# A change to a kernel

A Trainium2 kernel in raw Bass. Each change is traced through the code before it is run; then its result is given, and at the end why.

## The inputs

From the reference program:

~~~python
kernel_name = 'mk_perceiver_d1_seqx_r4_5c6122'
~~~

The reference program's inputs, by name, type and shape:

~~~text
x: float32 [8, 64, 256]
ctx_1024: float32 [8, 1601, 256]
L0_xattn_Wq: float32 [256, 256]
L0_xattn_bq: float32 [256]
L0_xattn_Wk: float32 [256, 256]
L0_xattn_bk: float32 [256]
L0_xattn_Wv: float32 [256, 256]
L0_xattn_bv: float32 [256]
L0_xattn_Wo: float32 [256, 256]
L0_xattn_bo: float32 [256]
L0_attn_key: float32 [4, 512, 256]
L0_attn_value: float32 [4, 512, 256]
L0_attn_in_proj_weight: float32 [768, 256]
L0_attn_out_proj_weight: float32 [256, 256]
L0_ffn_Wg: float32 [256, 8]
L0_ffn_bg: float32 [8]
L0_ffn_W1: float32 [8, 256, 1024]
L0_ffn_b1: float32 [8, 1024]
L0_ffn_W2: float32 [8, 1024, 256]
L0_ffn_b2: float32 [8, 256]
~~~

## The kernel

This version passes the check below. Parts that the changes do not touch are left out, as marked.

~~~python
from contextlib import ExitStack
import concourse.bass as bass
from concourse import mybir
F32 = mybir.dt.float32
F32R = mybir.dt.float32r
BF16 = mybir.dt.bfloat16
ACT = mybir.ActivationFunctionType
ALU = mybir.AluOpType
AX = mybir.AxisListType
P = 128
B, Q, D = 8, 64, 256
S = 1601
H, DK = 16, 16
DC = D // P
HG = P // DK
G = H // HG
PAIRS = HG // 2
TOK = B * Q
TT = TOK // P
KT = -(-S // P)
ROWS = [min(P, S - P * k) for k in range(KT)]
CW = 402
# ... lines 23 to 33 stand in the diff
SCALE = 0.25
FAR = -1e30
# ... lines 36 to 59 stand in the diff
            15: ["o0"], 16: ["o1"], 19: ["y2"], 21: ["xt2"], 22: ["router"], 24: ["gt"], 25: ["b2"]}
CHAIN_AT_LAST = {2: ["y1"], 4: ["xt1"], 5: ["qk", "v"], 7: ["s0"], 8: ["st00", "st01"], 10: ["s1"],
# ... lines 62 to 65 left out
SPLIT_W_AT = [5, 6, 7, 8, 9, 10, 11, 12]
# ... lines 67 to 72 stand in the diff
        chain = chain or {}
        self.chain = chain
        self.after_shift = after_shift
        self.before = before
        self.at = {}
        self.ahead = {}
# ... lines 79 to 87 left out
    def counts(self, n):
        a = sum(self.by_act[:n])
        return n, a, n - a
# ... lines 91 to 94 left out
    def wait_read_act(self, eng, by_act, kind):
        n = next(n for s in range(STEPS) for n, k, _ in self.at[s] if k == kind)
        eng.wait_ge(by_act, self.before[1] + self.counts(n + 1)[1])
    def wait_shift(self, eng, by_act, bi):
        if bi == 0:
            eng.wait_ge(by_act, self.before[1] - self.after_shift)
# ... lines 101 to 106 stand in the diff
                eng.wait_ge(by_act, self.before[1])
                eng.wait_ge(by_dve, self.before[2])
# ... lines 109 to 114 left out
def alternate(a, b):
    row = []
    while a or b:
        row += a[:1] + b[:1]
# ... lines 119 to 134 stand in the diff
    prologue = Units((0, 0, 0), 0, None, False)
# ... lines 136 to 142 stand in the diff
        order += [kind for kind, _ in row]
    prologue.by_act = [k in READ_BY_ACT for k in order]
    first = Units(prologue.total(), 2, None, after_shift=0)
# ... lines 146 to 149 left out
    last = Units(add(start, middle_total, TT - 2), 1, CHAIN_AT_LAST)
    tail = Units(add(last.before, last.total()), 0, CHAIN_ALONE, False)
    return prologue, first, middle, last, tail
PROLOGUE, FIRST, MIDDLE, LAST, TAIL = runs()
def perceiver_kernel(nc, x, ctx_t, w_t, wg_t, biases, bo_row, bg_row, w1, b1, w2, b2, eye, masks, causal, out):
    stack = ExitStack()
    with stack:
        def sem(name):
            return stack.enter_context(nc.semaphore(name))
        def sb(name, shape, dt=F32, where=stack):
            return where.enter_context(nc.sbuf_tensor(name, shape, dt))
        ident = sb("ident", [P, P])
        ones_bf = sb("ones_bf", [P, P], BF16)
        ident_bf = sb("ident_bf", [P, P], BF16)
        ones_f = sb("ones_f", [P, P])
        zero = sb("zero", [P, 1])
# ... lines 166 to 171 stand in the diff
        bg_sb = sb("bg_sb", [1, E])
# ... lines 173 to 179 left out
        w_sb = sb("w_sb", [P, 6, DC, D])
# ... lines 181 to 199 left out
        probs2 = sb("probs2", [P, G * 512])
# ... lines 201 to 210 left out
        attn = ExitStack()
        with attn:
            wk_hi = sb("wk_hi", [P, DC, D], F32R, attn)
# ... lines 214 to 243 stand in the diff
            w_hi_0 = sb("w_hi_0", [P, 2, DC * HID], F32R, moe)
# ... lines 245 to 249 left out
            shift2_alone = sb("shift2_alone", [P, G * PAIRS, P], BF16, moe)
            raw_sb = [raw_0, sb("raw_1", [P, 2, DC * HID], F32, moe)]
# ... lines 252 to 265 stand in the diff
        weights_in = sem("weights_in")
        x_in = sem("x_in")
        ctx_in = [sem(f"ctx_in{i}") for i in range(2)]
        consts_made = sem("consts_made")
        exponent_made = sem("exponent_made")
        kv_weights_split = sem("kv_weights_split")
# ... lines 272 to 274 left out
        xt_psum = sem("xt_psum")
# ... lines 276 to 287 stand in the diff
        ctx_lo_done = sem("ctx_lo_done")
        filled = sem("filled")
# ... lines 290 to 299 stand in the diff
        pv_done = sem("pv_done")
        summed = sem("summed")
        denom_done = sem("denom_done")
# ... lines 303 to 326 left out
        def is_first(b):
            return isinstance(b, int) and b == 0
# ... lines 329 to 341 left out
        def _(sp):
            sp.dma_start(x_all[:, :, :], x).then_inc(x_in, 16)
            def load(b, c):
                if not (is_first(b) and c < 2):
# ... lines 346 to 373 stand in the diff
            sp.dma_start(bias_sb[:, :, :], biases).then_inc(consts_in, 16)
            load(0, 1)
# ... lines 376 to 422 stand in the diff
                for i in range(2):
                    sp.wait_ge(w_split, (2 * p + i - 1) * 2 * PIECES)
# ... lines 425 to 429 left out
        def _(pool):
# ... lines 431 to 436 left out
            pool.dma_start(w_sb[:, 1:6], w_t[:, 1:6]).then_inc(weights_in, 16)
            pool.wait_ge(exponent_made, 1)
            def inverse_root(n, width=1):
# ... lines 440 to 471 stand in the diff
                        inverse_root(2 * t + 1)
# ... lines 473 to 479 left out
        def _(act):
            def split_hi(b, c):
# ... lines 482 to 494 stand in the diff
                src = bank[:, UNIT + n % RING, :]
# ... lines 496 to 512 stand in the diff
                elif kind == "qk":
                    nc.scalar.activation(k2_t[:, :, :], src[:, G * P:2 * G * P].rearrange("p (g n) -> p g n", g=G),
# ... lines 515 to 534 left out
                elif kind == "gt":
                    nc.scalar.activation(gates_t[:, :], src[0:E, 0:P], ACT.Copy).then_inc(read_act, 1)
            def step(units, s, t, b, parity):
                for late in (False, True):
# ... lines 539 to 546 stand in the diff
                step(PROLOGUE, k, 0, 0, 0)
# ... lines 548 to 550 left out
            act.wait_ge(consts_made, CONSTS_MADE)
            act.wait_ge(xt_psum, 1)
            nc.scalar.activation(xn_all_t[:, :, :], bank[:, 0:DC, :], ACT.Copy).then_inc(xt_ready, 1)
# ... lines 554 to 563 stand in the diff
                w, part = divmod(j, PIECES)
# ... lines 565 to 575 left out
            def tile(t, units, more):
                for s in range(STEPS):
                    bi, k = divmod(s, KT)
                    b = 2 * t + bi
                    n = b * KT + k
                    if k == SHIFT_AT:
                        for m, kind, u in units.at[s][:units.ahead[s]]:
                            unit(units, m, kind, u, t - 1, b + 1, (bi + 1) % 2)
                    act.wait_ge(scores_done, n + 1)
                    if not (is_first(b) and k < 2):
# ... lines 586 to 592 stand in the diff
                        split_w(0, 32, SPLIT_W_AT.index(k))
                    if k in SPLIT_AT and (more == 2 or more > bi and SPLIT_AT[k][0] == 1):
                        split_hi(b + SPLIT_AT[k][0], SPLIT_AT[k][1])
# ... lines 596 to 620 left out
        def _(dve):
            links = [0, 0]
            def link(ins):
                links[0] += 1
                ins.then_inc(dve_step, 1)
                dve.wait_ge(dve_step, links[1] + links[0])
# ... lines 627 to 648 left out
            def on_diagonal(dst, values, done):
                nc.vector.tensor_tensor(dst, ident[:, :].unsqueeze(1).broadcast_to([P, G * PAIRS, P]),
                                        values.unsqueeze(2).broadcast_to([P, G * PAIRS, P]), ALU.mult).then_inc(done, 1)
            def spread_own_queries(bi, dst):
                nc.vector.tensor_tensor(
# ... lines 654 to 669 stand in the diff
                    nc.vector.tensor_reduce(row_max[:, :], src[:, 0:E], AX.X, ALU.max, negate=True)\
# ... lines 671 to 675 left out
                if kind in READ_BY_ACT or kind == "K":
# ... lines 677 to 684 stand in the diff
                    nc.vector.tensor_tensor(x1[:, :], src[:, 0:D], x_tile if kind == "y1" else x1[:, :],
                                            ALU.add).then_inc(read_dve, 1)
# ... lines 687 to 748 left out
            for w, hi, lo in ((0, wk_hi, wk_lo), (1, wv_hi, wv_lo)):
                link(nc.vector.tensor_copy(hi[:, :, :], w_raw[:, w]))
                nc.vector.tensor_tensor(lo[:, :, :], w_raw[:, w], hi[:, :, :].bitcast(F32),
                                        ALU.subtract).then_inc(kv_weights_split, 1)
            for t in range(TT):
# ... lines 754 to 766 stand in the diff
            def prepare(k):
                for b, c in FIRST_SPLIT.get(k, []):
                    split_lo(b, c)
                if k == FIRST_STEPS - 1:
# ... lines 771 to 788 stand in the diff
            nc.vector.tensor_copy(causal_bf[:, :], causal_sb[:, :])
# ... lines 790 to 800 left out
            def tile(t, units, more, chain):
                for s in range(STEPS):
                    bi, k = divmod(s, KT)
# ... lines 804 to 809 stand in the diff
                        own_heads(bank[:, O, :], o_read, b)
                    if k == SHIFT_AT - 1 and more > bi:
                        n = max(n for j in range(s) for n, kind, _ in units.at[j] if kind == "M")
# ... lines 813 to 823 stand in the diff
                        split_lo(b + SPLIT_AT[k - 1][0], SPLIT_AT[k - 1][1])
                    if more == bi == 1 and k in SPLIT_W_AT:
                        split_w(0, SPLIT_W_AT.index(k), SPLIT_W_AT.index(k))
# ... lines 827 to 838 left out
            def gated_sum(e, first, last, at):
                for t in range(first, last):
                    ins = nc.vector.scalar_tensor_tensor(
                        out=x_all[:, t, :], in0=bank[:, at + t // 2, (t % 2) * D:(t % 2) * D + D],
                        scalar=gates[:, t, bass.ds(e, 1)], in1=x_all[:, t, :], op0=ALU.mult, op1=ALU.add)
                ins.then_inc(y_taken, 1)
            def split_h(c, n, width, wait):
# ... lines 846 to 849 left out
                nc.vector.tensor_tensor(h_lo[:, c % 4, 0:width], h_raw[:, c % 2, 0:width],
# ... lines 851 to 857 stand in the diff
                chain_between(TAIL, s, TT - 1)
                if s in FIRST_EXPERT_AT:
                    c = FIRST_EXPERT_AT.index(s)
# ... lines 861 to 867 stand in the diff
                    half = is_first(p) and i == 0
# ... lines 869 to 887 left out
        def _(pe):
            def split_product(dst, pairs, start=True, stop=True, **more):
                n = 0
                for (a_hi, a_lo), (b_hi, b_lo) in pairs:
                    for lhs, rhs in ((a_hi, b_hi), (a_hi, b_lo), (a_lo, b_hi)):
                        n += 1
# ... lines 894 to 906 stand in the diff
                return ins
            def unit(units, n, kind, u, t, b, parity):
                dst = bank[:, UNIT + n % RING, :]
                units.wait_free(pe, read_act, read_dve, n)
                if kind == "K":
# ... lines 912 to 914 left out
                    ins = split_product(dst[:, 0:CW], [((wk_hi[:, d, cols], wk_lo[:, d, cols]),
                                                        (ctx_hi[:, d, keys], ctx_lo[:, d, keys])) for d in range(DC)])
# ... lines 917 to 923 stand in the diff
                    keys = slice(u * P, u * P + ROWS[u])
                    if kind == "V":
                        c = next(c for c in range(NC) if EDGE[c + 1] >= keys.stop)
                        pe.wait_ge(ctx_lo_done, b * NC + c + 1)
# ... lines 928 to 941 stand in the diff
                        nc.tensor.matmul(dst[:, 0:D], o_t[:, g, :], w_sb[:, 1, g, :], start=(g == 0), stop=False)
# ... lines 943 to 981 left out
                elif kind in ("o0", "o1"):
                    bi = int(kind[1])
                    rows = slice(bi * Q, bi * Q + Q)
# ... lines 985 to 992 stand in the diff
                        ins = nc.tensor.matmul(dst[:, 0:D], o2_t[:, g, :], w_sb[:, 5, g, :], start=(g == 0),
# ... lines 994 to 1005 left out
                elif kind == "b2":
                    units.wait_read_act(pe, read_act, "gt")
                    ins = nc.tensor.matmul(dst[:, 0:D], gates_t[:, :], b2_sb[:, :], start=True, stop=True)
# ... lines 1009 to 1028 stand in the diff
                buf = (KT * bi + k) % 2
                pe.wait_ge(exp_done, n + 1)
                if k == 0 and not is_first(b):
# ... lines 1032 to 1042 stand in the diff
            pe.wait_ge(consts_in, CONST_DMAS * 16)
            pe.wait_ge(consts_made, CONSTS_MADE)
# ... lines 1045 to 1049 left out
            pe.wait_ge(kv_weights_split, 2)
            prepare(0)
            pe.wait_ge(weights_in, 48)
# ... lines 1053 to 1059 stand in the diff
                ins = nc.tensor.matmul(bank[0:1, O, 0:D], bias_sb[:, 2, c:c + 1], w_sb[:, 1, c, :], start=(c == 0),
                                       stop=(c == DC - 1))
            ins.then_inc(bo_psum, 1)
            for k in range(1, FIRST_STEPS):
                prepare(k)
            def tile(t, units):
                for s in range(STEPS):
                    bi, k = divmod(s, KT)
                    b = 2 * t + bi
                    if k == 2:
                        weigh(b, bi, 0)
                    for n, kind, u in units.at[s][:units.ahead[s]]:
                        unit(units, n, kind, u, t - 1, b + 1, (bi + 1) % 2)
                    scores(units, b, bi, k)
                    if k == 1 and not is_first(b):
                        denominators(b - 1)
                    for n, kind, u in units.at[s][units.ahead[s]:]:
                        if kind not in AFTER_WEIGHING:
                            unit(units, n, kind, u, t - 1, b + 1, (bi + 1) % 2)
                    if k == 0 and not is_first(b):
                        weigh(b - 1, (bi + 1) % 2, KT - 1)
                    if k >= 2:
                        weigh(b, bi, k - 1)
# ... lines 1083 to 1089 stand in the diff
                tile(t, MIDDLE(t))
# ... lines 1091 to 1099 left out
            def output(i, c, n, at, first, last):
                pe.wait_ge(h_split, n + 1)
                cols = slice(c * D, c * D + D)
                for t in range(first, last):
                    toks = slice((t - first) * P, (t - first) * P + P)
                    ins = split_product(bank[:, at + t // 2, (t % 2) * D:(t % 2) * D + D],
                                        [((h_hi[:, c % 4, toks], h_lo[:, c % 4, toks]),
                                          (w_hi[i][:, 1, cols], w_lo[i][:, 1, cols]))],
                                        start=(c == 0 and t % 2 == 0), stop=(c == HC - 1), skip_group_check=True)
                ins.then_inc(y_chunk, 1)
            for s in range(STEPS):
                for n, kind, u in TAIL.at[s]:
                    unit(TAIL, n, kind, u, TT - 1, B, 0)
                if s in FIRST_EXPERT_AT:
                    c = FIRST_EXPERT_AT.index(s)
                    if c == 0:
                        pe.wait_ge(w_split, 2 * PIECES)
                        pe.wait_ge(tile_done, HALF)
                    if c >= 2:
# ... lines 1119 to 1127 stand in the diff
            def experts(p):
# ... lines 1129 to 1152 left out
def kernel(**a):
# ... lines 1154 to 1165 left out
    row = np.arange(P)
    head = (row[:, None] // DK == np.arange(HG)[None]).astype(np.float32)
    parity = (row[:, None] // DK % 2 == np.arange(2)[None]).astype(np.float32)
# ... lines 1169 to 1181 left out
    for name, v in arrays.items():
        v = np.ascontiguousarray(v)
        feeds["in_" + name] = v
        args.append(nc.dram_tensor("in_" + name, v.shape, mybir.dt.from_np(v.dtype), kind="ExternalInput").ap())
# ... lines 1186 to 1189 left out
~~~

## The check

Each version is built for the chip and then run in the instruction-level simulator with its race detector on. The run must end, and the outputs must be finite and agree with the reference within bounds. A version can fail by a data race, a semaphore race, a deadlock, NaN or inf, wrong values, a read of memory that it has not written, or a refusal by the build. The simulator fills memory that was never written with NaN and refuses most reads of bytes that still belong to an earlier tile.

## Change 1, to the kernel above

~~~diff
--- before.py
+++ after.py
@@ -23,11 +23,9 @@
 CH = [0, 400, 800, S - CW]
 NC = len(CH)
 EDGE = [0] + [c + CW for c in CH]
-HALVES = [(0, EDGE[NC // 2]), (EDGE[NC // 2], S)]
-PARTS = 3
-K_STACK = [(0, 3), (0, 2), (0, 1)]
-Q_STACK = [0, 0, 0, 1, 1, 2]
-STACK = len(Q_STACK) * DK
+ROW_TILES = 2
+RT = P // ROW_TILES
+RH = HG // ROW_TILES
 E, HID = 8, 1024
 HC = HID // P
 EPS = 1e-5
@@ -36,24 +34,24 @@
 STEPS = 2 * KT
 CONST_DMAS, LATE_DMAS = 2, 6
 CONSTS_MADE = 4
-RING = 3
+RING = 5
 TILE_LINKS = 23
 K_UNITS = G * NC
 PIECES = 4
 PIECE = DC * HID // PIECES
-K_AT = {0: [0, 1], 1: [2, 3], 2: [4, 5], 4: [6, 7]}
+K_AT = {k: [k] for k in range(K_UNITS)}
 V_AT = {2: [0, 1]} | {k: [k - 1] for k in range(3, KT)}
-M_COUNT = {2: 3, 3: 4, 4: 4, 5: 4, 6: 4, 7: 4, 8: 3, 9: 3, 10: 3}
-M_AT = {k: range(sum(n for j, n in M_COUNT.items() if j < k), sum(n for j, n in M_COUNT.items() if j <= k))
-        for k in M_COUNT}
+def in_order(counts):
+    return {k: range(sum(n for j, n in counts.items() if j < k), sum(n for j, n in counts.items() if j <= k))
+            for k in counts}
+M_PAIRS = K_UNITS * PAIRS // ROW_TILES
+M_AT = in_order({1: 2, 2: 1, 3: 2, 4: 1, 5: 2, 6: 2, 7: 1, 8: 2, 9: 2, 10: 1})
 SPLIT_AT = {2: (1, 3), 6: (2, 0), 8: (2, 1), 10: (2, 2)}
 FIRST_K = {0: [0, 1], 1: [2, 3], 2: [4, 5], 3: [6, 7]}
-FIRST_V = {2: [0], 3: [1], 4: [2], 5: [3, 4], 6: [5, 6], 7: [7, 8], 8: [9], 9: [10], 10: [11]}
-FIRST_M = {2: range(0, 3), 3: range(3, 6), 4: range(6, 10), 5: range(10, 14), 6: range(14, 18), 7: range(18, 22),
-           8: range(22, 26), 9: range(26, 29), 10: range(29, 32)}
-FIRST_SPLIT = {0: [(0, 0), (0, 1)], 1: [(0, 2)], 2: [(0, 3)], 6: [(1, 0)], 8: [(1, 1)], 9: [(1, 2)]}
-FIRST_STEPS = 12
-LOAD_AT = [1, 4, 8, 10]
+FIRST_V = {1: [0], 2: [1], 3: [2, 3], 4: [4, 5], 5: [6, 7], 6: [8, 9], 7: [10], 8: [11]}
+FIRST_M = in_order({1: 2, 2: 2, 3: 3, 4: 3, 5: 2, 6: 2, 7: 2})
+FIRST_SPLIT = {0: [(0, 0), (0, 1)], 1: [(0, 2)], 2: [(0, 3)], 5: [(1, 0)], 7: [(1, 1)], 8: [(1, 2)]}
+FIRST_STEPS = 9
 SHIFT_AT = KT - 1
 LAST_V_AT = 1
 CHAIN_AT = {3: ["y1"], 5: ["xt1"], 6: ["qk", "v"], 8: ["s0"], 10: ["st00", "st01"], 12: ["s1"], 13: ["st10", "st11"],
@@ -67,6 +65,8 @@
 FIRST_EXPERT_AT = [1, 2, 4, 7, 8, 10, 11, 12]
 HALF = TT // 2
 AFTER_WEIGHING = {"V", "VL"}
+def both_tiles(pairs):
+    return [("M", ROW_TILES * u + r) for u in pairs for r in range(ROW_TILES)]
 READ_BY_ACT = {"v", "V", "VL", "X", "xt1", "qk", "st00", "st01", "st10", "st11", "xt2", "router", "gt"}
 class Units:
     def __init__(self, before, batch_after, chain, own=True, after_shift=len(V_AT[SHIFT_AT])):
@@ -101,6 +101,12 @@
         else:
             n = max(n for s in range(KT) for n, kind, _ in self.at[s] if kind == "X")
             eng.wait_ge(by_act, self.before[1] + self.counts(n + 1)[1])
+    def wait_keys(self, eng, by_dve, bi):
+        if bi == 0:
+            eng.wait_ge(by_dve, self.before[2])
+        else:
+            n = max(n for s in range(KT) for n, kind, _ in self.at[s] if kind == "K")
+            eng.wait_ge(by_dve, self.before[2] + self.counts(n + 1)[2])
     def wait_free(self, eng, by_act, by_dve, n):
         if n < RING:
             if n == 0 and not (isinstance(self.before[1], int) and self.before[1] == 0):
@@ -119,16 +125,22 @@
         a, b = a[1:], b[1:]
     return row
 def step_units(k, own, following, chain):
-    m = [("M", u) for u in M_AT.get(k, [])] if following else []
+    m = both_tiles(M_AT.get(k, [])) if following else []
     if following and k == SHIFT_AT:
         m = [("X", g) for g in range(G)]
     others = [("K", u) for u in K_AT.get(k, [])] if following else []
     others += [(c, 0) for c in chain]
-    row = m[:2] + alternate(others, m[2:])
-    ahead = len(m[:2])
+    row = m + others
+    ahead = len(m[:ROW_TILES])
     row += [("VL", KT - 1)] if own and k == LAST_V_AT else []
     row += [("V", u) for u in V_AT.get(k, [])] if following else []
     return ahead, row
+def unit_of_max(u):
+    c, rest = divmod(u, G * PAIRS)
+    g, rest = divmod(rest, PAIRS)
+    i, r = divmod(rest, ROW_TILES)
+    width = EDGE[c + 1] - EDGE[c]
+    return c, g, r * (PAIRS // ROW_TILES) + i, width + width % 2
 def add(a, b, times=1):
     return tuple(x + times * y for x, y in zip(a, b))
 def runs():
@@ -136,7 +148,8 @@
     order = []
     for s in range(FIRST_STEPS):
         others = [("K", u) for u in FIRST_K.get(s, [])] + [("V", u) for u in FIRST_V.get(s, [])]
-        row = alternate(others, [("M", u) for u in FIRST_M.get(s, [])])
+        row = alternate([[o] for o in others], [both_tiles([u]) for u in FIRST_M.get(s, [])])
+        row = [u for part in row for u in part]
         if s == FIRST_STEPS - 1:
             row = [("X", g) for g in range(G)]
         prologue.at[s] = [(len(order) + i, *r) for i, r in enumerate(row)]
@@ -166,6 +179,7 @@
         neg_half = sb("neg_half", [P, TT])
         unused = sb("unused", [P, 1])
         mask_sb = sb("mask_sb", [P, HG + 2])
+        row_mask = sb("row_mask", [P, RH])
         bias_sb = sb("bias_sb", [P, 3, DC])
         bo_sb = sb("bo_sb", [1, D])
         bo_all = sb("bo_all", [1, D])
@@ -214,30 +228,27 @@
             wk_lo = sb("wk_lo", [P, DC, D], F32R, attn)
             wv_hi = sb("wv_hi", [P, DC, D], F32R, attn)
             wv_lo = sb("wv_lo", [P, DC, D], F32R, attn)
-            q_hi = sb("q_hi", [P, B, G, Q], BF16, attn)
+            q_hi = sb("q_hi", [P, B, G, Q], F32R, attn)
+            q_lo = sb("q_lo", [P, B, G, Q], F32R, attn)
             ctx_hi = sb("ctx_hi", [P, DC, S], F32R, attn)
             ctx_lo = sb("ctx_lo", [P, DC, S], F32R, attn)
             ctx_raw = sb("ctx_raw", [P, 2, DC, CW], F32, attn)
-            k_parts = [sb(f"k_parts{i}", [P, PARTS, G, hi - lo], BF16, attn) for i, (lo, hi) in enumerate(HALVES)]
-            k_rest = sb("k_rest", [P, 2, CW], F32, attn)
+            k_hi, k_lo = [], []
+            for i in range(2):
+                k_hi.append(sb(f"k_hi{i}", [P, G, S], F32R, attn))
+                k_lo.append(sb(f"k_lo{i}", [P, G, S], F32R, attn))
             v_sb = sb("v_sb", [P, KT * D], F32, attn)
             probs = sb("probs", [P, 2, G * 512], F32, attn)
             prob_sum = sb("prob_sum", [P, G * 512], F32, attn)
-            qbd = sb("qbd", [P, G, HG, Q], BF16, attn)
-            q_stack = sb("q_stack", [STACK + 1, 2, HG, G, Q], BF16, attn)
+            qbd_hi = sb("qbd_hi", [P, 2, G, RH, Q], F32R, attn)
+            qbd_lo = sb("qbd_lo", [P, 2, G, RH, Q], F32R, attn)
             maxes = sb("maxes", [P, G * PAIRS, NC], F32, attn)
             neg_max = sb("neg_max", [P, G * PAIRS], F32, attn)
             shift = sb("shift", [P, G * PAIRS, P], BF16, attn)
-            pro = ExitStack()
-            with pro:
-                w_raw = sb("w_raw", [P, 2, DC, D], F32, pro)
-                xn_all = sb("xn_all", [P, TT, D], F32, pro)
-                xn_all_t = sb("xn_all_t", [P, DC, TOK], F32, pro)
-                q_rest = sb("q_rest", [P, B, G, Q], F32, pro)
-                q_mid = sb("q_mid", [P, B, G, Q], BF16, pro)
-                q_lo = sb("q_lo", [P, B, G, Q], BF16, pro)
-            SHARED = -(-5 * TOK * G * 4 // (S * 2))
-            k_stack = sb("k_stack", [STACK + 1, HG * G, S], BF16, attn)
+            shift_rows = sb("shift_rows", [P, 2, G, 512], BF16, attn)
+            w_raw = sb("w_raw", [P, 2, DC, D], F32, attn)
+            xn_all = sb("xn_all", [P, TT, D], F32, attn)
+            xn_all_t = sb("xn_all_t", [P, DC, TOK], F32, attn)
         moe = ExitStack()
         with moe:
             raw_0 = sb("raw_0", [P, 2, DC * HID], F32, moe)
@@ -252,14 +263,7 @@
             w_hi = [w_hi_0, sb("w_hi_1", [P, 2, DC * HID], F32R, moe)]
             w_lo = [w_lo_0, sb("w_lo_1", [P, 2, DC * HID], F32R, moe)]
         bank = stack.enter_context(nc.psum_tensor("bank", [P, 8, 512], F32))
-        UNIT, O = 4, 7
-        def key_part(part, c, g):
-            i = c * 2 // NC
-            lo = HALVES[i][0]
-            return k_parts[i][:, part, g, EDGE[c] - lo:EDGE[c + 1] - lo]
-        q_dram = nc.dram_tensor("q_dram", (STACK, HG, B, G * Q), BF16, kind="Internal").ap()
-        k_dram = [nc.dram_tensor(f"k_dram{i}", (PARTS, DK, HG, G, hi - lo), BF16, kind="Internal").ap()
-                  for i, (lo, hi) in enumerate(HALVES)]
+        UNIT, O = ROW_TILES, 7
         consts_in = sem("consts_in")
         late_in = sem("late_in")
         kv_weights_in = sem("kv_weights_in")
@@ -276,12 +280,7 @@
         xt_ready = sem("xt_ready")
         q_psum = sem("q_psum")
         q_hi_done = sem("q_hi_done")
-        q_rest_done = sem("q_rest_done")
-        q_mid_done = sem("q_mid_done")
         q_split = sem("q_split")
-        q_saved = sem("q_saved")
-        q_stacked = sem("q_stacked")
-        ones_row = sem("ones_row")
         bo_psum = sem("bo_psum")
         qbd_ready = sem("qbd_ready")
         ctx_hi_done = sem("ctx_hi_done")
@@ -290,10 +289,6 @@
         read_act = sem("read_act")
         read_dve = sem("read_dve")
         k_hi_done = sem("k_hi_done")
-        k_mid_done = sem("k_mid_done")
-        k_lo_done = sem("k_lo_done")
-        k_saved = [sem(f"k_saved{i}") for i in range(2)]
-        k_stacked = [sem(f"k_stacked{i}") for i in range(2)]
         shift_ready = sem("shift_ready")
         scores_done = sem("scores_done")
         exp_done = sem("exp_done")
@@ -346,28 +341,9 @@
                     sp.wait_ge(ctx_lo_done, b * NC + c - 1)
                 sp.dma_start(ctx_raw[:, c % 2, :, 0:EDGE[c + 1] - EDGE[c]],
                              ctx_t[b, :, :, EDGE[c]:EDGE[c + 1]]).then_inc(ctx_in[c % 2], 16)
-            def save_keys(b, i):
-                sp.wait_ge(k_lo_done, b * K_UNITS + (i + 1) * K_UNITS // 2)
-                if not is_first(b):
-                    sp.wait_ge(k_stacked[i], b * 16 * len(K_STACK))
-                for part in range(PARTS):
-                    sp.dma_start(k_dram[i][part].rearrange("i h g k -> h i (g k)"),
-                                 k_parts[i][:, part].rearrange("p g k -> p (g k)")).then_inc(k_saved[i], 16)
-            def stack_keys(b, i):
-                sp.wait_ge(k_saved[i], (b + 1) * 16 * PARTS)
-                rows = k_dram[i].rearrange("r i h g k -> (r i) (h g) k")
-                lo, hi = HALVES[i]
-                at = 0
-                for first, last in K_STACK:
-                    sp.dma_start(k_stack[at:at + (last - first) * DK, :, lo:hi],
-                                 rows[first * DK:last * DK]).then_inc(k_stacked[i], 16)
-                    at += (last - first) * DK
             def load_expert(e, i):
                 sp.dma_start(raw_sb[i][:, 0], w1[e]).then_inc(w_in[i], 16)
                 sp.dma_start(raw_sb[i][:, 1], w2[e]).then_inc(w_in[i], 16)
-            def stack_queries(b, parity):
-                sp.dma_start(q_stack[0:STACK, parity].rearrange("p h g q -> p h (g q)"),
-                             q_dram[:, :, bass.ds(b, 1), :].rearrange("p h b q -> p h (b q)")).then_inc(q_stacked, 16)
             sp.dma_start(w_raw[:, :, :, :], w_t[:, 6:8]).then_inc(kv_weights_in, 16)
             sp.dma_start(ident[:, :], eye).then_inc(consts_in, 16)
             load(0, 0)
@@ -376,47 +352,16 @@
             for dst, src in ((bo_sb[:, :], bo_row), (bg_sb[:, :], bg_row), (wg_sb[:, :, :], wg_t),
                              (b1_sb[:, :, :], b1), (b2_sb[:, :], b2), (causal_sb[:, :], causal)):
                 sp.dma_start(dst, src).then_inc(late_in, 16)
-            load(0, 2)
-            load(0, 3)
-            sp.wait_ge(q_split, 1)
-            for r, part in enumerate(Q_STACK):
-                sp.dma_start(q_dram[r * DK:(r + 1) * DK].rearrange("i h b q -> h i (b q)"),
-                             (q_hi, q_mid, q_lo)[part][:, :, :, :].rearrange("p b g q -> p (b g q)")).then_inc(q_saved, 16)
-            sp.wait_ge(q_saved, 16 * len(Q_STACK))
-            stack_queries(0, 0)
-            load(1, 0)
-            load(1, 1)
-            save_keys(0, 0)
-            save_keys(0, 1)
-            load(1, 2)
-            stack_keys(0, 0)
-            load(1, 3)
-            def tile(t, more):
-                for s in range(STEPS):
-                    bi, k = divmod(s, KT)
-                    b = 2 * t + bi
-                    if k == 0:
-                        if not is_first(b):
-                            sp.wait_ge(scores_done, b * KT)
-                        stack_keys(b, 1)
-                        if more > bi:
-                            stack_queries(b + 1, (bi + 1) % 2)
-                    elif k == LAST_V_AT + 1 and more == bi == 1:
-                        sp.wait_ge(scores_done, b * KT + k + 1)
-                        load_expert(0, 0)
-                    elif k == 2 and more > bi:
-                        save_keys(b + 1, 0)
-                    elif k == 5 and more > bi:
-                        save_keys(b + 1, 1)
-                    elif k == 7 and more > bi:
-                        sp.wait_ge(scores_done, b * KT + -(-HALVES[0][1] // P))
-                        stack_keys(b + 1, 0)
-                    if k in LOAD_AT and more == 2:
-                        load(b + 2, LOAD_AT.index(k))
-            tile(0, 2)
-            with sp.Fori(1, TT - 1) as t:
-                tile(t, 2)
-            tile(TT - 1, 1)
+            for c in range(2, NC):
+                load(0, c)
+            for c in range(NC):
+                load(1, c)
+            with sp.Fori(1, TT) as t:
+                for bi in range(2):
+                    for c in range(NC):
+                        load(2 * t + bi, c)
+            sp.wait_ge(scores_done, (B - 1) * KT + LAST_V_AT + 2)
+            load_expert(0, 0)
             sp.wait_ge(denom_done, B)
             load_expert(1, 1)
             with sp.Fori(1, E // 2) as p:
@@ -440,32 +385,15 @@
                 pool.wait_ge(stats_ready, n)
                 nc.gpsimd.tensor_tensor(rstd[:, 0:width], var_eps[:, 0:width], neg_half[:, 0:width],
                                         ALU.pow).then_inc(rstd_ready, 1)
-            def spread_queries(b):
-                nc.gpsimd.tensor_tensor(
-                    qbd[:, :, :, :],
-                    q_hi[:, bass.ds(b, 1)].rearrange("p b g q -> p (b g) q").unsqueeze(2).broadcast_to([P, G, HG, Q]),
-                    mask_sb[:, 0:HG].unsqueeze(1).unsqueeze(3).broadcast_to([P, G, HG, Q]),
-                    ALU.mult).then_inc(qbd_ready, 1)
             inverse_root(1, TT)
+            pool.wait_ge(consts_made, CONSTS_MADE)
             pool.wait_ge(rstd_ready, 1)
-            nc.gpsimd.memset(k_stack[STACK:STACK + 1, SHARED:, :], 1.0).then_inc(ones_row, 1)
-            pool.wait_ge(consts_made, CONSTS_MADE)
-            pool.wait_ge(weights_in, 48)
-            pool.wait_ge(q_hi_done, G)
-            pool.wait_ge(ones_row, 1)
-            spread_queries(0)
-            pool.wait_ge(qbd_ready, 1)
-            pool.wait_ge(kv_weights_split, 2)
-            pool.wait_ge(q_saved, 16 * len(Q_STACK))
-            nc.gpsimd.memset(k_stack[STACK:STACK + 1, 0:SHARED, :], 1.0).then_inc(ones_row, 1)
             def tile(t, more, chain):
                 for s in range(STEPS):
                     bi, k = divmod(s, KT)
                     b = 2 * t + bi
                     if not more == bi == 1:
                         sum_probabilities(nc.gpsimd, pool, b, k, s)
-                    if k == 0 and more > bi:
-                        spread_queries(b + 1)
                     if "y1" in chain.get(s, []):
                         inverse_root(2 * t)
                     if "y2" in chain.get(s, []):
@@ -482,13 +410,6 @@
                 act.wait_ge(ctx_in[c % 2], 16 * (2 * b + c // 2 + 1))
                 nc.scalar.activation(ctx_hi[:, :, EDGE[c]:EDGE[c + 1]], ctx_raw[:, c % 2, :, 0:EDGE[c + 1] - EDGE[c]],
                                      ACT.Copy).then_inc(ctx_hi_done, 1)
-            def middle_parts(units, s, b):
-                for n, kind, u in units.at[s]:
-                    if kind == "K":
-                        c, g = divmod(u, G)
-                        act.wait_ge(read_dve, units.before[2] + units.counts(n + 1)[2])
-                        nc.scalar.activation(key_part(1, c, g), k_rest[:, u % 2, 0:EDGE[c + 1] - EDGE[c]],
-                                             ACT.Copy).then_inc(k_mid_done, 1)
             def unit(units, n, kind, u, t, b, parity):
                 if kind == "M" or kind in ("y1", "s0", "s1", "o0", "o1", "y2", "b2"):
                     return
@@ -496,17 +417,14 @@
                 units.wait_filled(act, filled, n)
                 if kind == "K":
                     c, g = divmod(u, G)
-                    if not is_first(b) and u % (K_UNITS // 2) == 0:
-                        act.wait_ge(k_saved[2 * u // K_UNITS], b * 16 * PARTS)
-                    nc.scalar.activation(key_part(0, c, g), src[:, EDGE[c] - CH[c]:CW],
+                    nc.scalar.activation(k_hi[parity][:, g, EDGE[c]:EDGE[c + 1]], src[:, EDGE[c] - CH[c]:CW],
                                          ACT.Identity, bias=bias_sb[:, 1, g:g + 1]).then_inc(k_hi_done, 1)
                 elif kind in ("V", "VL"):
                     nc.scalar.activation(v_sb[0:ROWS[u], u * D:u * D + D], src[0:ROWS[u], 0:D],
                                          ACT.Copy).then_inc(read_act, 1)
                 elif kind == "X":
-                    nc.scalar.activation(q_stack[STACK:STACK + 1, parity, :, u, :],
-                                         src[STACK:STACK + 1, :].rearrange("p (h q) -> p h q", h=HG),
-                                         ACT.Copy).then_inc(read_act, 1)
+                    nc.scalar.activation(shift_rows[:, parity, u, :], src, ACT.Copy,
+                                         scale=1.0 / RT).then_inc(read_act, 1)
                 elif kind == "xt1":
                     nc.scalar.activation(xn_t[:, :, :].rearrange("p c n -> p (c n)"), src[:, 0:D],
                                          ACT.Copy).then_inc(read_act, 1)
@@ -539,8 +457,6 @@
                     for n, kind, u in units.at[s]:
                         if (kind in AFTER_WEIGHING) == late and not (kind == "X" and units is not PROLOGUE):
                             unit(units, n, kind, u, t, b, parity)
-                    if not late:
-                        middle_parts(units, s, b)
             def prepare(k):
                 for b, c in FIRST_SPLIT.get(k, []) if k else []:
                     split_hi(b, c)
@@ -554,10 +470,8 @@
             prepare(0)
             act.wait_ge(q_psum, 1)
             for g in range(G):
-                nc.scalar.activation(q_hi[:, :, g, :], bank[:, 2 + g, :].rearrange("p (b q) -> p b q", b=B),
+                nc.scalar.activation(q_hi[:, :, g, :], bank[:, g, :].rearrange("p (b q) -> p b q", b=B),
                                      ACT.Identity, bias=bias_sb[:, 0, g:g + 1]).then_inc(q_hi_done, 1)
-            act.wait_ge(q_rest_done, G)
-            nc.scalar.activation(q_mid[:, :, :, :], q_rest[:, :, :, :], ACT.Copy).then_inc(q_mid_done, 1)
             for k in range(1, FIRST_STEPS):
                 prepare(k)
             def split_w(i, count, j):
@@ -586,7 +500,7 @@
                         act.wait_ge(pv_done, n - 1)
                         act.wait_ge(summed, n - 1)
                     nc.scalar.activation(probs[0:ROWS[k], s % 2, :].rearrange("p (g n) -> p g n", g=G),
-                                         bank[0:ROWS[k], 2 * (s % 2):2 * (s % 2) + 2, :], ACT.Exp,
+                                         bank[0:ROWS[k], 0:ROW_TILES, :], ACT.Exp,
                                          scale=SCALE).then_inc(exp_done, 1)
                     step(units, s, t - 1, b + 1, (bi + 1) % 2)
                     if more == bi == 1 and k in SPLIT_W_AT:
@@ -654,16 +568,21 @@
                     dst[:, :, :, :], q2_t[:, :, bi * Q:bi * Q + Q].unsqueeze(2).broadcast_to([P, G, HG, Q]),
                     mask_sb[:, 0:HG].unsqueeze(1).unsqueeze(3).broadcast_to([P, G, HG, Q]),
                     ALU.mult).then_inc(qbd2_ready, 1)
-            def unit(units, n, kind, u, t, b):
+            def spread_queries(b, parity):
+                mask = row_mask[:, :].unsqueeze(1).unsqueeze(3).broadcast_to([P, G, RH, Q])
+                for part, dst in ((q_hi, qbd_hi), (q_lo, qbd_lo)):
+                    values = part[:, bass.ds(b, 1)].rearrange("p b g q -> p (b g) q").bitcast(F32)
+                    ins = nc.vector.tensor_tensor(dst[:, parity], values.unsqueeze(2).broadcast_to([P, G, RH, Q]),
+                                                  mask, ALU.mult)
+                ins.then_inc(qbd_ready, 1)
+            def unit(units, n, kind, u, t, b, parity):
                 src = bank[:, UNIT + n % RING, :]
                 if kind == "K":
                     c, g = divmod(u, G)
-                    if not (is_first(b) and u < 2):
-                        dve.wait_ge(k_lo_done, b * K_UNITS + u - 1)
                     dve.wait_ge(k_hi_done, b * K_UNITS + u + 1)
                     nc.vector.scalar_tensor_tensor(
-                        out=k_rest[:, u % 2, 0:EDGE[c + 1] - EDGE[c]], in0=src[:, EDGE[c] - CH[c]:CW],
-                        scalar=bias_sb[:, 1, g:g + 1], in1=key_part(0, c, g),
+                        out=k_lo[parity][:, g, EDGE[c]:EDGE[c + 1]], in0=src[:, EDGE[c] - CH[c]:CW],
+                        scalar=bias_sb[:, 1, g:g + 1], in1=k_hi[parity][:, g, EDGE[c]:EDGE[c + 1]].bitcast(F32),
                         op0=ALU.add, op1=ALU.subtract).then_inc(read_dve, 1)
                 elif kind == "router":
                     units.wait_filled(dve, filled, n)
@@ -677,8 +596,8 @@
                     return
                 units.wait_filled(dve, filled, n)
                 if kind == "M":
-                    c, pair = divmod(u, G * PAIRS)
-                    nc.vector.tensor_reduce(maxes[:, pair, c:c + 1], src[:, 0:EDGE[c + 1] - EDGE[c]], AX.X,
+                    c, g, j, width = unit_of_max(u)
+                    nc.vector.tensor_reduce(maxes[:, g * PAIRS + j, c:c + 1], src[:, 0:width], AX.X,
                                             ALU.max).then_inc(read_dve, 1)
                 elif kind in ("y1", "y2"):
                     x_tile = x_all[:, bass.ds(t, 1), :].rearrange("p a n -> p (a n)")
@@ -754,13 +673,6 @@
                 normalize(xn_all[:, t, :], x_all[:, t, :], 1, xn_ready, t)
             dve.wait_ge(consts_in, CONST_DMAS * 16)
             nc.vector.tensor_copy(ident_bf[:, :], ident[:, :]).then_inc(consts_made, 1)
-            def low_parts(units, s, b):
-                for _, kind, u in units.at[s]:
-                    if kind == "K":
-                        c, g = divmod(u, G)
-                        dve.wait_ge(k_mid_done, b * K_UNITS + u + 1)
-                        nc.vector.tensor_tensor(key_part(2, c, g), k_rest[:, u % 2, 0:EDGE[c + 1] - EDGE[c]],
-                                                key_part(1, c, g), ALU.subtract).then_inc(k_lo_done, 1)
             def find_shift():
                 link(nc.vector.tensor_reduce(neg_max[:, :], maxes[:, :, :], AX.X, ALU.max, negate=True))
                 on_diagonal(shift[:, :, :], neg_max[:, :], shift_ready)
@@ -771,18 +683,18 @@
                     dve.wait_ge(read_dve, PROLOGUE.total()[2])
                     find_shift()
                 for n, kind, u in PROLOGUE.at[k]:
-                    unit(PROLOGUE, n, kind, u, 0, 0)
-                low_parts(PROLOGUE, k, 0)
+                    unit(PROLOGUE, n, kind, u, 0, 0, 0)
             prepare(0)
             for g in range(G):
                 dve.wait_ge(q_hi_done, g + 1)
                 nc.vector.scalar_tensor_tensor(
-                    out=q_rest[:, :, g, :], in0=bank[:, 2 + g, :].rearrange("p (b q) -> p b q", b=B),
-                    scalar=bias_sb[:, 0, g:g + 1], in1=q_hi[:, :, g, :], op0=ALU.add,
-                    op1=ALU.subtract).then_inc(q_rest_done, 1)
-            dve.wait_ge(q_mid_done, 1)
-            nc.vector.tensor_tensor(q_lo[:, :, :, :], q_rest[:, :, :, :], q_mid[:, :, :, :], ALU.subtract)\
-                .then_inc(q_split, 1)
+                    out=q_lo[:, :, g, :], in0=bank[:, g, :].rearrange("p (b q) -> p b q", b=B),
+                    scalar=bias_sb[:, 0, g:g + 1], in1=q_hi[:, :, g, :].bitcast(F32), op0=ALU.add,
+                    op1=ALU.subtract).then_inc(q_split, 1)
+            dve.wait_ge(weights_in, 48)
+            link(nc.vector.tensor_tensor(row_mask[:, :], mask_sb[:, 0:RH], mask_sb[:, RH:HG], ALU.add))
+            dve.wait_ge(q_split, G)
+            spread_queries(0, 0)
             for k in range(1, FIRST_STEPS):
                 prepare(k)
             dve.wait_ge(late_in, LATE_DMAS * 16)
@@ -804,6 +716,10 @@
                     b = 2 * t + bi
                     if more == bi == 1:
                         sum_probabilities(nc.vector, dve, b, k, s)
+                    if k == 0 and more > bi:
+                        if not is_first(b):
+                            dve.wait_ge(scores_done, b * KT)
+                        spread_queries(b + 1, (bi + 1) % 2)
                     if k == 1 and not is_first(b):
                         dve.wait_ge(denom_done, b)
                         at = (bi + 1) % 2 * Q
@@ -813,11 +729,10 @@
                         dve.wait_ge(read_dve, units.before[2] + units.counts(n + 1)[2])
                         find_shift()
                     for m, kind, u in units.at[s]:
-                        unit(units, m, kind, u, t - 1, b + 1)
+                        unit(units, m, kind, u, t - 1, b + 1, (bi + 1) % 2)
                     if k == 1 and not is_first(b):
                         divide_heads(o_t[:, :, at:at + Q], o_ready)
                     after_units(units, s)
-                    low_parts(units, s, b + 1)
                     if chain:
                         chain_between(units, s, t - 1)
                     if k - 1 in SPLIT_AT and (more == 2 or more > bi and SPLIT_AT[k - 1][0] == 1):
@@ -851,7 +766,7 @@
                                         h_hi[:, c % 4, 0:width].bitcast(F32), ALU.subtract).then_inc(h_split, 1)
             for s in range(STEPS):
                 for m, kind, u in TAIL.at[s]:
-                    unit(TAIL, m, kind, u, TT - 1, B)
+                    unit(TAIL, m, kind, u, TT - 1, B, 0)
                     if kind == "s0":
                         after_units(TAIL, s, "s0")
                 after_units(TAIL, s, "y1", "y2", "s1")
@@ -861,7 +776,7 @@
                     split_h(c, c, HALF * P, c >= 4)
                 elif s == FIRST_EXPERT_AT[-1] + 3:
                     dve.wait_ge(y_chunk, HC)
-                    gated_sum(0, 0, HALF, 3)
+                    gated_sum(0, 0, HALF, O)
             def experts(p, more):
                 for i in range(2):
                     e = 2 * p + i
@@ -894,13 +809,19 @@
                         last = nc.tensor.matmul(dst, lhs, rhs, start=(start and n == 1),
                                                 stop=(stop and n == 3 * len(pairs)), **more)
                 return last
-            def weigh_heads(dst_bank, at, lhs, p_rows, start, stop):
+            def weigh_heads(dst_bank, at, lhs, p_rows, start, stop, place):
                 for g in range(G):
                     for j in range(PAIRS):
+                        m = place(g, j)
                         ins = nc.tensor.matmul(dst_bank[32 * j:32 * j + 32, (at + g) * P:(at + g + 1) * P], lhs(g, j),
-                                               p_rows[:, (g * PAIRS + j) * P:(g * PAIRS + j + 1) * P],
+                                               p_rows[:, m * P:(m + 1) * P],
                                                start=(start and g == 0), stop=stop, skip_group_check=True)
                 return ins
+            def by_group(g, j):
+                return g * PAIRS + j
+            def by_row_tile(g, j):
+                r, i = divmod(j, PAIRS // ROW_TILES)
+                return (r * G + g) * (PAIRS // ROW_TILES) + i
             def transposes(dst):
                 for c in range(DC):
                     ins = nc.tensor.transpose(dst[:, c * P:c * P + P], xn[:, c * P:c * P + P], ident[:, :])
@@ -917,7 +838,7 @@
                 elif kind == "X":
                     if u == 0:
                         pe.wait_ge(shift_ready, b + 1)
-                    ins = nc.tensor.matmul(dst[STACK:P, :], ones_bf[:, 0:P - STACK],
+                    ins = nc.tensor.matmul(dst[:, :], ones_bf[:, :],
                                            shift[:, u * PAIRS:(u + 1) * PAIRS].rearrange("p j c -> p (j c)"),
                                            start=True, stop=True)
                 elif kind in ("V", "VL"):
@@ -928,14 +849,16 @@
                     ins = split_product(dst[0:ROWS[u], 0:D], [((ctx_hi[:, d, keys], ctx_lo[:, d, keys]),
                                                                (wv_hi[:, d, :], wv_lo[:, d, :])) for d in range(DC)])
                 elif kind == "M":
-                    c, pair = divmod(u, G * PAIRS)
-                    g, j = divmod(pair, PAIRS)
-                    if pair == 0:
-                        pe.wait_ge(k_hi_done, b * K_UNITS + G * (c + 1))
+                    c, g, j, width = unit_of_max(u)
+                    r, i = divmod(j, PAIRS // ROW_TILES)
+                    if u % PAIRS == 0:
+                        pe.wait_ge(k_hi_done, b * K_UNITS + G * c + g + 1)
                         pe.wait_ge(qbd_ready, b + 1)
-                    ins = nc.tensor.matmul(dst[:, 0:EDGE[c + 1] - EDGE[c]],
-                                           qbd[:, g, 2 * j:2 * j + 2, :].rearrange("p s q -> p (s q)"),
-                                           key_part(0, c, g), start=True, stop=True)
+                    rows = slice(RT * r, RT * r + RT)
+                    ins = nc.tensor.matmul(dst[:, 0:width],
+                                           qbd_hi[rows, parity, g, 2 * i:2 * i + 2, :].rearrange("p s q -> p (s q)"),
+                                           k_hi[parity][rows, g, EDGE[c + 1] - width:EDGE[c + 1]],
+                                           start=True, stop=True)
                 elif kind == "y1":
                     pe.wait_ge(o_ready, 2 * t + 2)
                     for g in range(G):
@@ -985,8 +908,9 @@
                     units.wait_read_act(pe, read_act, f"st{bi}1")
                     nc.tensor.matmul(dst[:, 0:E], ones_bf[:, :], ident_bf[:, 0:E], start=True, stop=True)
                     weigh_heads(dst, 0, lambda g, j: v2[rows, g * P + 32 * j:g * P + 32 * j + 32], probs2[rows, :],
-                                True, True)
-                    ins = weigh_heads(dst, G, lambda g, j: ones_f[rows, 0:32], probs2[rows, :], False, True)
+                                True, True, by_group)
+                    ins = weigh_heads(dst, G, lambda g, j: ones_f[rows, 0:32], probs2[rows, :], False, True,
+                                      by_group)
                 elif kind == "y2":
                     pe.wait_ge(o2_ready, 2 * (t + 1))
                     for g in range(G):
@@ -1009,20 +933,25 @@
                 ins.then_inc(filled, 1)
             def scores(units, b, bi, k):
                 n = b * KT + k
-                rows, buf = ROWS[k], (KT * bi + k) % 2
-                if not (is_first(b) and k < 2):
-                    pe.wait_ge(exp_done, n - 1)
+                rows = ROWS[k]
+                if not (is_first(b) and k == 0):
+                    pe.wait_ge(exp_done, n)
                 if k == 0:
-                    pe.wait_ge(q_stacked, (b + 1) * 16)
                     units.wait_shift(pe, read_act, bi)
-                    pe.wait_ge(k_stacked[0], (b + 1) * 16 * len(K_STACK))
-                if k == HALVES[0][1] // P:
-                    pe.wait_ge(k_stacked[1], (b + 1) * 16 * len(K_STACK))
+                    units.wait_keys(pe, read_dve, bi)
+                keys = slice(k * P, k * P + rows)
                 for g in range(G):
-                    for h in range(HG):
-                        ins = nc.tensor.matmul(bank[0:rows, 2 * buf + g, h * Q:h * Q + Q],
-                                               k_stack[:, h * G + g, k * P:k * P + rows], q_stack[:, bi, h, g, :],
-                                               start=True, stop=True)
+                    for part in range(4):
+                        for r in range(ROW_TILES):
+                            at = slice(RT * r, RT * r + RT)
+                            if part < 3:
+                                stays = (k_hi, k_hi, k_lo)[part][bi][at, g, keys]
+                                moves = (qbd_hi, qbd_lo, qbd_hi)[part][at, bi, g].rearrange("p h q -> p (h q)")
+                            else:
+                                stays = ones_bf[at, 0:rows]
+                                moves = shift_rows[at, bi, g, r * RH * Q:(r + 1) * RH * Q]
+                            ins = nc.tensor.matmul(bank[0:rows, r, g * RH * Q:(g + 1) * RH * Q], stays, moves,
+                                                   start=(part == 0), stop=(part == 3))
                 ins.then_inc(scores_done, 1)
             def weigh(b, bi, k):
                 n = b * KT + k
@@ -1032,11 +961,11 @@
                     pe.wait_ge(o_read, b)
                 rows = slice(0, ROWS[k])
                 weigh_heads(bank[:, O, :], 0, lambda g, j: v_sb[rows, k * D + g * P + 32 * j:k * D + g * P + 32 * j + 32],
-                            probs[rows, buf, :], k == 0, k == KT - 1).then_inc(pv_done, 1)
+                            probs[rows, buf, :], k == 0, k == KT - 1, by_row_tile).then_inc(pv_done, 1)
             def denominators(b):
                 pe.wait_ge(summed, (b + 1) * KT)
-                weigh_heads(bank[:, O, :], G, lambda g, j: ones_f[:, 0:32], prob_sum[:, :], False, True)\
-                    .then_inc(denom_done, 1)
+                weigh_heads(bank[:, O, :], G, lambda g, j: ones_f[:, 0:32], prob_sum[:, :], False, True,
+                            by_row_tile).then_inc(denom_done, 1)
             def prepare(k):
                 for n, kind, u in PROLOGUE.at[k]:
                     unit(PROLOGUE, n, kind, u, 0, 0, 0)
@@ -1053,7 +982,7 @@
             pe.wait_ge(xt_ready, 1)
             for g in range(G):
                 for c in range(DC):
-                    ins = nc.tensor.matmul(bank[:, 2 + g, :], w_sb[:, 0, c, g * P:g * P + P], xn_all_t[:, c, :],
+                    ins = nc.tensor.matmul(bank[:, g, :], w_sb[:, 0, c, g * P:g * P + P], xn_all_t[:, c, :],
                                            start=(c == 0), stop=(c == DC - 1))
             ins.then_inc(q_psum, 1)
             for c in range(DC):
@@ -1083,7 +1012,6 @@
                     for n, kind, u in units.at[s]:
                         if kind in AFTER_WEIGHING:
                             unit(units, n, kind, u, t - 1, b + 1, (bi + 1) % 2)
-            pe.wait_ge(ones_row, 2)
             pe.wait_ge(late_in, LATE_DMAS * 16)
             tile(0, FIRST)
             with pe.Fori(1, TT - 1) as t:
@@ -1119,9 +1047,9 @@
                         pe.wait_ge(h_ready, c - 1)
                     hidden(0, c, c % 2, 0, HALF)
                     if c > 0:
-                        output(0, c - 1, c - 1, 3, 0, HALF)
+                        output(0, c - 1, c - 1, O, 0, HALF)
                 elif s == FIRST_EXPERT_AT[-1] + 1:
-                    output(0, HC - 1, HC - 1, 3, 0, HALF)
+                    output(0, HC - 1, HC - 1, O, 0, HALF)
             pe.wait_ge(tile_done, TT)
             pe.wait_ge(h_ready, HC)
             pe.wait_ge(y_taken, 1)
~~~

### Trace

1. The diff in order.
 - Constants: `HALVES`, `PARTS` and the stacks go; `ROW_TILES = 2`, `RT = 64`, `RH = 4` come; `RING` goes 3 to 5.
 - Schedule: `K_AT`, `M_AT`, `FIRST_V`, `FIRST_M`, `FIRST_SPLIT` are new; `FIRST_STEPS` goes 12 to 9.
 - Units: `wait_keys`, `both_tiles`, `unit_of_max`; the prologue row alternates groups.
 - Buffers: `k_parts`, `k_stack`, `q_stack`, `qbd` and the DRAM scratch go; `k_hi/k_lo`, `q_hi/q_lo`, `qbd_hi/lo`, `shift_rows`, `row_mask` come. `UNIT` goes 4 to 2.
 - SP: the save and stack DMAs go; plain context loads remain.
 - Pool: query spreading and the ones memsets go.
 - ACT: K high part, X copy scaled by 1/64, q from banks 0 and 1, Exp from banks 0 and 1.
 - DVE: K low part, `spread_queries`, M reduce, `gated_sum` at bank O.
 - PE: row-tiled M and scores, full X, `place` in `weigh_heads`, q to banks 0 and 1, first expert output at O.

2. PSUM map. Scores use banks 0 and 1, units use 2 + n%5 = 2..6, O is 7: eight banks, disjoint. The q product uses banks 0 and 1 after `pe.wait_ge(xt_ready, 1)`, which follows the ACT read of the transposes there. Can the first scores overwrite q before DVE reads it? Prologue M waits `qbd_ready` 1, and the spread is issued after `dve.wait_ge(q_split, G)`, so both reads of q have finished. Closed.

3. Row tiles. The Trainium skill's PSUM page says two row tiles may not write one bank at once. In `scores`, tile r writes `bank[0:rows, r, ...]`, so r=0 goes to bank 0 and r=1 to bank 1. The two M units of one pair have n differing by 1 and different banks modulo 5, and reuse of a bank is ordered by `wait_free`. Closed.

4. Indices of M. u=0,1,2,3 give rest 0..3, (i,r) = (0,0),(0,1),(1,0),(1,1), j = 0,2,1,3. Tile r holds heads 4r..4r+3, and `row_mask` has column h%4 set for a partition of head h, so columns 2i and 2i+1 are heads 2j and 2j+1. Widths are 402, 400, 400 and 399 made 400; the last slice is 1201:1601, and column 1201 comes from chunk 2, whose K units precede. `k_hi_done >= b*8 + 2c+g+1` covers u=0,4,8,... Counts in `M_AT` sum to 16 pairs, as do those in `FIRST_M` (2+2+3+3+2+2+2). Pair p needs K unit p//2: in the prologue pairs 4..6 at step 3 need K2 and K3, issued at step 1. No waiting cycle there.

5. Shift rows. X gives the negated maximum on all 128 partitions, scaled by 1/64; 64 rows of ones restore it. Columns r*256..r*256+255 of group g are pairs 2r and 2r+1, matching `qbd`. Rewriting `shift_rows` alternates by parity. The Exp output order is (r, g, i), and `by_row_tile` gives (r*2+g)*2+i. These agree.

6. Scores buffering. Only one pair of banks remains; `pe.wait_ge(exp_done, n)` for k=0 of batch 1 is exp_done 13, the thirteenth Exp, ordered. `wait_keys` waits for the DVE K low reads, which come after `k_hi_done`. For the spread of batch b+1, `scores_done >= b*KT` means batch b-1, the last user of that parity, has finished its scores. Closed.

7. SBUF size. Removed: 2048+19212+3216+2048+4096+51232 = 81852 bytes (the old prologue buffers shared the `k_stack` span). Added: 8192+51232+8192+4096+12288+16 = 84016 bytes. Growth is 2164 bytes; the full total cannot be formed from the printed lines. The later `raw_0` of 16384 bytes covers the four weight splits and q_hi, q_lo if it is laid over the start of `attn`; its load waits `(B-1)*KT + 3` scores, past the last VL at step 1.

8. V schedule of the prologue. KT = 13, so a batch needs V tiles 0..11 plus VL for 12. `FIRST_V` lists 0 at step 1, 1 at 2, 2 and 3 at 3, 4 and 5 at 4, 6 and 7 at 5, 8 and 9 at 6, 10 at 7, and `8: [11]`. The loop is `for s in range(FIRST_STEPS)`, s = 0..8. Does step 8 keep its V unit? The printed lines form `row` from `others` and the M pairs, then run `if s == FIRST_STEPS - 1: row = [("X", g) for g in range(G)]`. With `FIRST_STEPS = 9` the test holds at s = 8, and the assignment replaces the row. V 11 is discarded, and `prologue.at[8]` holds only two X units. Before the change the X step was 11 and the last V was at step 10, so nothing was lost.

9. Can another unit write V 11 for batch 0? The own unit in the first tile is `("VL", KT - 1)`, tile 12 only. `V_AT` puts `("V", 11)` at k = 12 of tile 0, but that is for batch b+1 = 1. PE at s = 12 runs `weigh(b, bi, k - 1)`, which is `weigh(0, 0, 11)`, before the loop over `AFTER_WEIGHING` units that contains V. It reads `v_sb[rows, 11*256 + ...]`, columns 2816..3071, over 128 partitions. The only printed writer of `v_sb` is ACT's V/VL copy, and for u = 11 that copy first runs after the matmul. Those bytes are unwritten at the read on every schedule.

10. Would the missing unit hang anything instead? The counts in `Units` are derived from the shortened `order`, so `filled`, `read_act` and the ring slots stay consistent. `weigh` waits on `exp_done` n+1 = 12, which ACT reaches, so the matmul is issued and does consume the unwritten operand.

11. Remaining places. The first expert's output at bank O starts after `tile_done` HALF; the lines around the last `denominators` are left out and do not settle that order. The zero written-state of PSUM is not at issue: scores start each group with `start=(part == 0)`.

12. Weighing. Indices, banks and waits hold up in steps 2 to 6. Steps 8 and 9 give a certain fault: batch 0 weighs V tile 11, which was never produced. Since never-written memory is NaN, the NaN outcome is the nearest alternative naming, but the first event is the read of unwritten `v_sb`. The forecast is a failure by reading memory never written.

Verdict before the run: it reads memory that it has not written, or goes out of bounds (chance of passing: 4 in 100).

### Result

The version read memory that it had not written, or went out of bounds.

~~~text
RuntimeError: Attempt to read data for sbuf tensor v_sb (id: 68) accessed memory that's uninitialized
~~~

## Trying a fix

Steps 8 and 9 of the trace found this fault: the uninitialized `v_sb` of the message is V tile 11 of batch 0, listed at step 8 of `FIRST_V`, whose row the X assignment replaces. This repair issues it before that row; step 8 keeps both X units last.

~~~diff
--- before.py
+++ after.py
@@ -49,5 +49,5 @@
 SPLIT_AT = {2: (1, 3), 6: (2, 0), 8: (2, 1), 10: (2, 2)}
 FIRST_K = {0: [0, 1], 1: [2, 3], 2: [4, 5], 3: [6, 7]}
-FIRST_V = {1: [0], 2: [1], 3: [2, 3], 4: [4, 5], 5: [6, 7], 6: [8, 9], 7: [10], 8: [11]}
+FIRST_V = {1: [0], 2: [1], 3: [2, 3], 4: [4, 5], 5: [6, 7], 6: [8, 9], 7: [10, 11]}
 FIRST_M = in_order({1: 2, 2: 2, 3: 3, 4: 3, 5: 2, 6: 2, 7: 2})
 FIRST_SPLIT = {0: [(0, 0), (0, 1)], 1: [(0, 2)], 2: [(0, 3)], 5: [(1, 0)], 7: [(1, 1)], 8: [(1, 2)]}
~~~

Step 7 becomes V10, two M units, V11, two M units, so ACT writes tile 11 before `weigh(0, 0, 11)`. Its context chunk 3 is split at step 2 and replaced only in tile 0. Counts follow from `order`, and X stays last. No buffer grows. The remaining risk is a second fault behind the first, in the left-out expert lines or in a race not reached before. Chance of passing: 82 in 100.

The patched version passed the check.

The run confirms that V tile 11 was the missing writer and that no second fault hid behind it in the simulator; the patched version was not run on a chip. The patch cures the fault and gives up no printed part of the change: V 11 moves one step earlier, beside V 10. Appending the X units to `row` instead of replacing it would be another place to mend, but that version was not run.

## Why change 1 failed

The deciding rule is in `runs()`: the row of step `FIRST_STEPS - 1` is replaced, so none of `FIRST_K`, `FIRST_V` and `FIRST_M` may place a unit there. Before the change no table placed a unit after step 10, and X stood at step 11.

A chip would be harmed, by the code: batch 0 would weigh keys 1408 to 1535 with stale SBUF bytes as values (not run).

The trace in hindsight. The forecast was right, and steps 8 and 9 decided it. Step 10 rightly found that the shortened counts hang nothing before the read. Recounting gives 16 pairs in both M tables, widths 402, 400, 400 and 399 made 400, and SBUF growth of 84016 - 81852 = 2164 bytes. Step 7 left the full total open, and its placement of `raw_0` over the start of `attn` was conditional; step 11 left the first expert's order at bank O to lines left out. The build and the passing run of the patched version settle space and the bank O order for the build and simulator only.

To carry over. When a change shortens a step count whose last step's row is overwritten by a special case, check that no schedule table still places a unit at that last step, and trace each tile's first reader to a writer for the first batch.
